# A change to a kernel

A Trainium2 kernel in raw Bass. Each change is traced through the code before it is run; then its result is given, and at the end why.

## The inputs

From the reference program:

~~~python
kernel_name = 'mk_flamingo_gated_d1_seqx_r2_d42bd2'
~~~

The reference program's inputs, by name, type and shape:

~~~text
x: float32 [8, 224, 512]
ctx_1024: float32 [8, 750, 512]
g_xattn: float32 [1]
g_ffn: float32 [1]
L0_xattn_Wq: float32 [512, 512]
L0_xattn_Wkv: float32 [512, 1024]
L0_xattn_Wout: float32 [512, 512]
L0_xattn_gm: float32 [512]
L0_xattn_bm: float32 [512]
L0_xattn_gl: float32 [512]
L0_xattn_bl: float32 [512]
L0_ffn_W_fc: float32 [2048, 512]
L0_ffn_W_proj: float32 [512, 2048]
~~~

## The kernel

This version passes the check below. Parts that the changes do not touch are left out, as marked.

~~~python
from contextlib import ExitStack
import concourse.bass as bass
from concourse import mybir
F32 = mybir.dt.float32
F32R = mybir.dt.float32r
BF16 = mybir.dt.bfloat16
ALU = mybir.AluOpType
ACT = mybir.ActivationFunctionType
AX = mybir.AxisListType
P = 128
EPS = 1e-5
LOWEST = -3.0e38
# ... lines 13 to 15 left out
def flamingo_block(nc, x, ctx_in, g_xattn, g_ffn, Wq, Wkv, Wout, gm, bm, gl, bl, WfcT, WprojT, out):
    B, L, D = x.shape
    T = ctx_in.shape[1]
    F = WfcT.shape[1]
    DH = 64
    HEADS = D // DH
    DC = D // P
    LT = L // 2
    CTX_TILES = 6
    CT = T // CTX_TILES
# ... lines 26 to 28 left out
    PAIRS = HEADS // 2
    QSCALE = float(DH) ** 0.5
    ROWS = [CT] * CTX_TILES + [LT] * 2
    AT = [t * CT for t in range(CTX_TILES)] + [T, T + LT]
# ... lines 33 to 37 left out
    GROUP_AT = [0, 4 * CT, KEYS]
    PASSES = ((0, 0), (0, 1), (1, 0))
    TG = 512
    GROUPS = -(-B * L // TG)
    LAST_TG = B * L - (GROUPS - 1) * TG
    FC = F // P
    assert CT * CTX_TILES == T and CT <= P and HALF <= 512 and D == 512
    assert 0 < LAST_TG <= TG // 2 and DC == 4 and LAST_TG % P == 0 and GROUPS == 4
    TOK = [TG, TG, LAST_TG, TG]
    NT = [n // P for n in TOK]
    T0 = [sum(NT[:g]) for g in range(GROUPS + 1)]
# ... lines 49 to 54 stand in the diff
    keep = ExitStack()
    with keep:
        def sb(stack, name, shape, dt=F32):
            return stack.enter_context(nc.sbuf_tensor(name, shape, dt))
        def sem(name):
            return keep.enter_context(nc.semaphore(name))
        ident = sb(keep, "ident", [P, P])
        ident_b = sb(keep, "ident_b", [P, P], BF16)
        ones = sb(keep, "ones", [P, DH])
        gate_in = sb(keep, "gate_in", [P, 2])
        gate = sb(keep, "gate", [P, 2])
# ... lines 66 to 80 left out
        score = keep.enter_context(nc.psum_tensor("score", [P, 4, 512], F32))
        work = [keep.enter_context(nc.psum_tensor(f"work{i}", [P, 512], F32)) for i in range(2)]
        maxes = keep.enter_context(nc.psum_tensor("maxes", [P, 512], F32))
        heads_out = keep.enter_context(nc.psum_tensor("heads_out", [P, 512], F32))
        a = ExitStack()
        dshift_in = sb(a, "dshift_in", [P, 2, DC, P], F32R)
        sb(a, "spare", [P, 2 * D])
        xin = sb(a, "xin", [P, TILES, D])
        wq = sb(a, "wq", [P, 2, DC, D], F32R)
        wk = sb(a, "wk", [P, 2, DC, D], F32R)
        wv = sb(a, "wv", [P, 2, DC, D], F32R)
# ... lines 92 to 95 left out
        vrow = sb(a, "vrow", [P, D])
        sb(a, "spare2", [P, 4 * L - D])
        vals = sb(a, "vals", [P, TILES, D])
# ... lines 99 to 102 left out
        oT = sb(a, "oT", [P, 2, PAIRS, L], F32R)
        wo = sb(a, "wo", [P, 2, DC, D], F32R)
        xres = sb(a, "xres", [P, 2, D])
        a.close()
        bb = ExitStack()
        zt = sb(bb, "zt", [P, 4, D])
        zT = sb(bb, "zT", [P, 2, DC, TG], F32R)
        wf = sb(bb, "wf", [P, 2, FC, DC * P], F32R)
        neuron = sb(bb, "neuron", [P, 2 * DC * TG])
        wp = sb(bb, "wp", [P, 2, FC, D], F32R)
        relu = sb(bb, "relu", [P, 2, TG])
        h32 = sb(bb, "h32", [P, 2, TG])
# ... lines 115 to 120 stand in the diff
        PIECES = [("up", j) for j in range(EARLY)]
        for j in range(FC):
            PIECES.append(("down", j))
            if j + EARLY < FC:
                PIECES.append(("up", j + EARLY))
        WITH = [range(EARLY + 2 * j, min(EARLY + 2 * j + 2, len(PIECES))) for j in range(FC)]
        assert sum(map(len, WITH)) + EARLY == len(PIECES)
        def stage(n):
            return neuron[:, n % SLOTS * 512:(n % SLOTS + 1) * 512]
        def piece(n, part):
            kind, j = PIECES[n]
            return (wf if kind == "up" else wp)[:, part, j, :]
        def group_rows(d, g):
# ... lines 134 to 142 stand in the diff
            return work[(3 * c + u) % 2]
        def value_bank(t):
            return work[(t + t // VF) % 2]
        def tile_bank(t):
            return score[:, t % 4, :]
        def out_bank(b, i):
            return score[:, i, :] if isinstance(b, int) else work[i]
        def up_bank(j):
            return work[j % 2]
        ident_ready = sem("ident_ready")
# ... lines 153 to 207 left out
        o_done = sem("o_done")
# ... lines 209 to 216 left out
        fin_in = sem("fin_in")
# ... lines 218 to 225 left out
        z_lo = sem("z_lo")
        up_mm = sem("up_mm")
        relu_done = sem("relu_done")
        h_done = sem("h_done")
        h_hi = sem("h_hi")
        h_lo = sem("h_lo")
        down_mm = sem("down_mm")
        y_mm = sem("y_mm")
        y_done = sem("y_done")
        lif = sem("lif")
        spk_done = sem("spk_done")
        spkT_mm = sem("spkT_mm")
        fin_done = sem("fin_done")
# ... lines 239 to 244 left out
        NA = B
# ... lines 246 to 248 left out
        def _(sp):
            def load_tile(b, t):
                sp.dma_start(xin[0:ROWS[t], t, :], tile_src(b, t)).then_inc(x_in[t], 16)
            def load_residual(b, i):
                sp.dma_start(xres[0:LT, i, :], x[b, i * LT:(i + 1) * LT, :]).then_inc(res_in[i], 16)
            def refill(b):
                for g in range(2):
                    sp.wait_ge(tr_done, b * 2 * DC + (g + 1) * DC)
                    for t in range(4 * g, 4 * g + 4):
                        load_tile(b + 1, t)
            def residual(b, last):
                for i in range(2):
                    sp.wait_ge(x1_done[i], b + 2)
                    rows = x1_dram.rearrange("(b i r) d -> b i r d", b=B, i=2)[b, i]
                    sp.dma_start(rows, xres[0:LT, i, :]).then_inc(x1_out[i], 16)
                    sp.wait_ge(x1_out[i], b * 16 + 16)
                    if not last:
                        load_residual(b + 1, i)
            def load_weight(i, w, at):
                sp.dma_start(at, w.rearrange("(k p) n -> p k n", p=P)).then_inc(w_in[i], 16)
            for t in range(4):
                load_tile(0, t)
            for i, v in enumerate((gm, bm, gl, bl)):
                sp.dma_start(vectors[i * DC:(i + 1) * DC, :],
                             v.rearrange("(k p) -> k p", p=P)).then_inc(vec_in, 16)
            load_weight(0, Wkv[:, 0:D], staged[0])
# ... lines 275 to 277 left out
            sp.wait_ge(w_lo[0], 1)
            load_weight(2, Wkv[:, D:2 * D], staged[2])
            sp.wait_ge(w_lo[1], 1)
            load_weight(3, Wout, staged[3])
            sp.dma_start(gate_in[:, 0:1], g_xattn).then_inc(small_in, 16)
            sp.dma_start(gate_in[:, 1:2], g_ffn).then_inc(small_in, 16)
            for i in range(2):
                load_residual(0, i)
            refill(0)
            with sp.Fori(1, NA - 1) as b:
                refill(b)
                residual(b - 1, False)
            def load_z(g):
                sp.dma_start(zt[:, 0:NT[g], :], group_rows(x1_dram, g)).then_inc(zt_in, 16)
            load_z(0)
            residual(NA - 2, False)
            def load_fin(g):
# ... lines 295 to 301 stand in the diff
                kind, j = PIECES[n]
                if n >= SLOTS:
                    sp.wait_ge(fw_lo, n - SLOTS + 1)
                if kind == "up":
                    sp.dma_start(stage(n).rearrange("p (k f) -> p k f", k=DC),
                                 WfcT.rearrange("(k p) (j f) -> j p k f", p=P, f=P)[j]).then_inc(fw_in[n % SLOTS], 16)
                else:
                    sp.dma_start(stage(n), WprojT[j * P:(j + 1) * P, :]).then_inc(fw_in[n % SLOTS], 16)
            sp.wait_ge(kq_mm, NA * 12)
            sp.wait_ge(v_mm, NA * TILES)
            for n in range(SLOTS - 1):
                load_piece(n)
            sp.wait_ge(s_mm, NA * PAIRS * STEPS_S)
# ... lines 315 to 317 left out
            residual(NA - 1, True)
# ... lines 319 to 321 left out
            sp.wait_ge(zt_mm, T0[1])
            load_z(1)
            for g in range(1, GROUPS):
                if g < FINAL:
                    sp.wait_ge(zt_mm, T0[g + 1])
                    load_z(g + 1)
                store_fin(g - 1)
                sp.wait_ge(fin_out, T0[g] * 16)
                load_fin(g)
            store_fin(FINAL)
            sp.wait_ge(fin_out, T0[GROUPS] * 16)
        @block.tensor
        def _(pe):
            def product(bank, lhs, rhs, chunks, passes=PASSES):
                n = 0
                for i, j in passes:
                    for k in range(chunks):
                        mm = pe.matmul(bank, lhs(i, k), rhs(j, k), start=(n == 0),
                                       stop=(n == len(passes) * chunks - 1))
                        n += 1
                return mm
            def transposes(b, g, first=False):
                pe.wait_ge(ln_done, b * TILES + 4 * (g + 1))
                for k in range(DC):
                    if g == 1:
                        pe.wait_ge(xlo_done, b * 2 * DC + (k + 1))
                    elif not first:
                        pe.wait_ge(top_done, b * PAIRS * FOLDS - FOLDS - (2 if k < 2 else 0))
                    for t in range(4 * g, 4 * g + 4):
                        at = AT[t] - GROUP_AT[g]
                        mm = pe.transpose(score[:, k, at:at + ROWS[t]], xin[0:ROWS[t], t, k * P:(k + 1) * P],
                                          ident[0:ROWS[t], 0:ROWS[t]])
                    mm.then_inc(tr_done, 1)
            def keys_queries(b, c, us=range(3), first=False):
                cols = slice(c * P, (c + 1) * P)
                for u in us:
# ... lines 358 to 362 left out
                    elif n == 9:
                        pe.wait_ge(v_lat, b * VL + 1)
                    elif n == 10:
                        pe.wait_ge(v_lat, b * VL + 2)
                    elif n == 11:
                        pe.wait_ge(kq_done, b * 12 + 10)
                    elif n >= 2 or not first:
                        pe.wait_ge(kq_done, b * 12 + (n - 1))
                    bank = kq_bank(c, u)
                    if u < 2:
                        lo, hi = (0, HALF) if u == 0 else (HALF, KEYS)
                        mm = product(bank[:, 0:hi - lo], lambda i, k: wk[:, i, k, cols],
                                     lambda i, k: xT[:, i, k, lo:hi], DC)
                    else:
                        mm = product(bank[:, 0:L], lambda i, k: wq[:, i, k, cols],
                                     lambda i, k: xT[:, i, k, T:KEYS], DC)
                    mm.then_inc(kq_mm, 1)
            def values(b, t):
                if t < 2:
                    pe.wait_ge(kq_done, b * 12 + (7 + t))
                elif t < 4:
                    pe.wait_ge(v_done, b * VF + (t - 1))
                elif t < 6:
                    pe.wait_ge(x1_done[t - 4], b + 1)
                    pe.wait_ge(v_done, b * VF + (t - 1))
                elif t == 6:
# ... lines 389 to 393 left out
            def scores(b, p, half, first=False, last=False):
                s = p % 2
                pe.wait_ge(kq_done, b * 12 + (3 * p + 3))
                n = b * PAIRS + p
                for k in (2 * half, 2 * half + 1):
                    if k >= 2:
                        pe.wait_ge(*((s_copied, n * COPIES + 2) if k == 2 else (top_done, n * FOLDS + 2)))
                    elif p == 3 and last:
                        pe.wait_ge(z_lo, 2 * k + 2)
                    elif p == 3:
                        pe.wait_ge(xlo_done, b * 2 * DC + (3 * DC + 2 * k + 2))
                    elif first:
# ... lines 406 to 408 left out
                    for t in (2 * k, 2 * k + 1):
                        for n_, (i, j) in enumerate(PASSES):
                            for e in range(2):
                                rows = slice(e * DH, (e + 1) * DH)
                                mm = pe.matmul(score[0:ROWS[t], 2 * (k % 2) + e, t % 2 * L:(t % 2 + 1) * L],
                                               kst[rows, s, i, AT[t]:AT[t] + ROWS[t]], qst[rows, s, j, :],
                                               start=(n_ == 0), stop=(n_ == 2))
                    mm.then_inc(s_mm, 1)
            def max_transposes(b, p):
                pe.wait_ge(sub_done, b * HEADS + 2 * p)
                for e in range(2):
                    pe.wait_ge(mx_done, b * HEADS + (2 * p + e + 1))
                    for i in range(2):
                        at = (2 * e + i) * P
                        mm = pe.transpose(maxes[0:LT, at:at + CT], mx[0:CT, e, i * LT:(i + 1) * LT],
                                          ident[0:CT, 0:CT])
                mm.then_inc(mxT_mm, 1)
            def max_rows(b, p):
                pe.wait_ge(qmax_done, b * PAIRS + (p + 1))
                for e in range(2):
                    for i in range(2):
                        n = 2 * e + i
                        mm = pe.transpose(maxes[0:CT, n * LT:(n + 1) * LT],
                                          qmax[0:LT, n:n + 1].to_broadcast([LT, CT]), ident[0:LT, 0:LT])
                mm.then_inc(mxb_mm, 1)
            def attend(b, p, bank=heads_out):
                pe.wait_ge(v_done, b * VF + VF)
                if bank is heads_out:
                    pe.wait_ge(on_done, b * PAIRS + p)
                pe.wait_ge(exp_done, b * HEADS + (2 * p + 2))
                for t in range(TILES):
                    if t >= VF:
                        pe.wait_ge(v_lat, b * VL + (t - VF + 1))
                    for e in range(2):
                        h = 2 * p + e
                        mm = pe.matmul(bank[e * DH:(e + 1) * DH, 0:L], vals[0:ROWS[t], t, h * DH:(h + 1) * DH],
                                       probs[0:ROWS[t], h % 4, t * L:(t + 1) * L],
                                       start=(t == 0), stop=(t == TILES - 1))
                mm.then_inc(pv_mm, 1)
            def totals(b, p, bank=heads_out):
                if bank is heads_out:
                    pe.wait_ge(dsum_done, b * PAIRS + (p + 1))
                else:
                    pe.wait_ge(last_sum, 4)
                for e in range(2):
                    mm = pe.matmul(bank[e * DH:(e + 1) * DH, L:2 * L], ones[0:CT, :],
                                   dsum[0:CT, (2 * p + e) % 4, :], start=True, stop=True)
                mm.then_inc(pv_done, 1)
            def out_projection(b, last):
                pe.wait_ge(o_done, b * PAIRS + PAIRS)
                for i in range(2):
                    if not last:
                        pe.wait_ge(v_done, b * VF + (VF + i + 3))
                    product(out_bank(b, i)[0:LT, :], lambda m, p: oT[:, m, p, i * LT:(i + 1) * LT],
                            lambda k, p: wo[:, k, p, :], PAIRS).then_inc(wo_mm, 1)
            def group_transpose(g, i):
                pe.wait_ge(z_done, T0[g] + (i + 1))
                bank = z_bank(g, i)
                for k in range(DC):
                    mm = pe.transpose(bank[:, k * P:(k + 1) * P], zt[:, i, k * P:(k + 1) * P], ident[:, :])
                mm.then_inc(zt_mm, 1)
            def up(g, j):
                n = TOK[g]
                if g == 0 and j < 2:
                    pe.wait_ge(kq_done, NA * 12 - 1 + j)
                elif j < 2:
                    pe.wait_ge(relu_done, g * FC)
                else:
                    pe.wait_ge(relu_done, g * FC + (j - 1))
                pe.wait_ge(fw_lo, PIECES.index(("up", j)) + 1)
# ... lines 479 to 526 left out
            def last_batch(b):
# ... lines 528 to 540 left out
                for i in range(4):
                    pe.wait_ge(top_done, (b * PAIRS + 2) * FOLDS + (4 if i < 2 else 6))
# ... lines 543 to 555 left out
                attend(b, 3, maxes)
                totals(b, 3, maxes)
                pe.wait_ge(top_done, NA * PAIRS * FOLDS)
                out_projection(b, True)
            def columns(out, w, cols):
                for i in range(DC):
                    at = out[:, i, :]
                    n = 0
                    for m, r in PASSES:
                        for k in range(DC):
                            mm = pe.matmul(at, w[:, m, k, i * P:(i + 1) * P], shift_in[:, r, :, k],
                                           start=(n == 0), stop=(n == len(PASSES) * DC - 1))
                            n += 1
                return mm
            def shift_bank(i):
                return maxes[:, i * 2 * DC:(i + 1) * 2 * DC].rearrange("p (c v) -> p c v", v=2)
# ... lines 572 to 574 left out
            pe.transpose(heads_out[:, 0:4 * DC], vectors[:, :], ident[0:4 * DC, 0:4 * DC]).then_inc(vec_mm, 1)
# ... lines 576 to 595 left out
            product(heads_out[0:LT, :], lambda i, k: dshift_in[:, i, k, 0:LT],
# ... lines 597 to 603 left out
            values(0, 2)
            values(0, 3)
            scores(0, 1, 1)
            pe.wait_ge(w_lo[3], 1)
            pe.wait_ge(v_row, 1)
            with pe.Fori(0, NA - 1) as b:
                batch(b)
            last_batch(NA - 1)
            def group_transposes(g):
                for i in range(NT[g]):
# ... lines 614 to 620 stand in the diff
                pe.wait_ge(h_lo, g * FC + (j + 1))
                if j == 0 and ds[0] == 0:
                    pe.wait_ge(y_done, g * DC)
                pe.wait_ge(fw_lo, PIECES.index(("down", j)) + 1)
                for d in ds:
                    for m, (w, a_) in enumerate(PASSES):
                        mm = pe.matmul(score[:, d, 0:n], wp[:, w, j, d * P:(d + 1) * P], h_part(g, j, a_)[:, 0:n],
                                       start=(j == 0 and m == 0), stop=(j == FC - 1 and m == 2))
                    if j == FC - 1:
                        mm.then_inc(y_mm, 1)
                    elif d == DC - 1:
                        mm.then_inc(down_mm, 1)
            def last_down(at, n, bank):
                if bank == 0:
                    pe.wait_ge(y_done, FINAL * DC + 1)
                d = DC - 1
                for j in range(FC):
                    for m, (w, a_) in enumerate(PASSES):
                        mm = pe.matmul(score[:, bank, 0:n], wp[:, w, j, d * P:(d + 1) * P],
                                       h_part(FINAL, j, a_)[:, at:at + n],
                                       start=(j == 0 and m == 0), stop=(j == FC - 1 and m == 2))
# ... lines 642 to 661 stand in the diff
                    if j == 2:
                        for i in range(2):
                            pe.wait_ge(x1_done[i], NA + 1)
                    if j > 1:
                        up(0, j)
                        down(0, j - 2)
                group_transposes(1)
                down(0, FC - 2)
                down(0, FC - 1)
            def second_group():
                pe.wait_ge(z_lo, T0[2])
                for j in range(FC):
                    up(1, j)
                    if j >= 2:
                        down(1, j - 2)
                    if j == 13:
                        spikes_back(0, 0, 1)
                    if j == 14:
                        spikes_back(0, 2, 3)
                group_transposes(2)
                down(1, FC - 2)
                down(1, FC - 1)
            def third_group():
                pe.wait_ge(z_lo, T0[3])
                for j in range(FC):
# ... lines 687 to 696 stand in the diff
            def final_group():
                pe.wait_ge(z_lo, T0[4])
                for j in range(FC):
# ... lines 700 to 716 stand in the diff
            final_group()
        @block.scalar
        def _(act):
            def copy_scores(b, p, *steps, first=False):
                if not first and steps[0] == 0:
                    act.wait_ge(pv_mm, b * PAIRS + (p - 1))
                    act.wait_ge(dsum_done, b * PAIRS + (p - 1))
                for k in steps:
                    act.wait_ge(s_mm, (b * PAIRS + p) * STEPS_S + (k + 1))
                    r = ROWS[2 * k]
                    for e in range(2):
                        act.activation(probs[0:r, (2 * p + e) % 4, 2 * k * L:(2 * k + 2) * L],
                                       score[0:r, 2 * (k % 2) + e, 0:2 * L], ACT.Copy).then_inc(s_copied, 1)
# ... lines 730 to 734 left out
            def kq_hi_parts(b, c, *us, first=False):
                s = c % 2
                if not first:
                    act.wait_ge(s_mm, b * PAIRS * STEPS_S + (c - 1) * STEPS_S)
                for u in us:
                    act.wait_ge(kq_mm, b * 12 + (3 * c + u + 1))
                    bank = kq_bank(c, u)
                    if u == 0:
                        act.activation(kst[:, s, 0, 0:HALF], bank[:, 0:HALF], ACT.Identity,
                                       bias=shift[:, 0, c, 0:1]).then_inc(kq_hi, 1)
                    elif u == 1:
                        act.activation(kst[:, s, 0, HALF:T], bank[:, 0:T - HALF], ACT.Identity,
                                       bias=shift[:, 0, c, 0:1])
                        act.activation(kst[:, s, 0, T:KEYS], bank[:, T - HALF:KEYS - HALF], ACT.Identity,
                                       bias=shift[:, 0, c, 1:2]).then_inc(kq_hi, 1)
                    else:
                        act.activation(qst[:, s, 0, :], bank[:, 0:L], ACT.Identity,
                                       bias=shift[:, 1, c, 1:2]).then_inc(kq_hi, 1)
            def variances(b, g):
                act.wait_ge(mv_done, b * TILES + 4 * (g + 1))
                act.activation(nmu[:, 4 * g:4 * g + 4], mv[:, 4 * g:4 * g + 4, 0], ACT.Copy, scale=-1.0)
# ... lines 756 to 767 left out
            def copy_values(b, *ts):
                act.wait_ge(pv_mm, b * PAIRS)
                for t in ts:
                    act.wait_ge(v_mm, b * TILES + (t + 1))
                    act.activation(vals[0:ROWS[t], t, :], value_bank(t)[0:ROWS[t], :], ACT.Copy).then_inc(v_done, 1)
            def hi_chunks(b, g, *ks):
                for k in ks:
# ... lines 775 to 778 left out
                    if g == 0:
                        act.activation(xT[:, 0, k, 0:4 * CT], score[:, k, 0:4 * CT], ACT.Copy,
                                       scale=gain[:, 0, k:k + 1]).then_inc(xhi_done, 1)
                    else:
                        act.activation(xT[:, 0, k, 4 * CT:T], score[:, k, 0:2 * CT], ACT.Copy,
                                       scale=gain[:, 0, k:k + 1])
                        act.activation(xT[:, 0, k, T:KEYS], score[:, k, 2 * CT:2 * CT + L], ACT.Copy,
                                       scale=gain[:, 2, k:k + 1]).then_inc(xhi_done, 1)
            def heads_hi(b, p):
                act.wait_ge(on_done, b * PAIRS + (p + 1))
# ... lines 789 to 791 left out
            def group_hi(g, *tiles):
                for i in tiles:
                    act.wait_ge(zt_mm, T0[g] + (i + 1))
                    act.activation(zT[:, 0, :, i * P:(i + 1) * P],
                                   z_bank(g, i).rearrange("p (k r) -> p k r", k=DC),
                                   ACT.Copy).then_inc(z_hi, 1)
            def split_weights(*pieces):
                for n in pieces:
                    act.wait_ge(fw_in[n % SLOTS], 16 * (n // SLOTS + 1))
                    act.activation(piece(n, 0), stage(n), ACT.Copy).then_inc(fw_hi, 1)
            def group_variances(g):
                act.wait_ge(g_mv, T0[g + 1])
                act.activation(nmu[:, 0:4], mv[:, 0:4, 0], ACT.Copy, scale=-1.0)
# ... lines 805 to 810 left out
            def last_batch(b):
# ... lines 812 to 835 left out
                split_weights(4, 5)
                heads_hi(b, 3)
                split_weights(6, 7)
# ... lines 839 to 882 left out
            def split_hi(i, w):
                act.wait_ge(w_in[i], 16)
                act.activation(w[:, 0], staged[i], ACT.Copy,
                               scale=QSCALE if i == 1 else 1.0).then_inc(w_hi, 1)
            def take_shift(i, ready, done):
                act.wait_ge(ready, 1)
                act.activation(shift[:, i], maxes[:, i * 2 * DC:(i + 1) * 2 * DC].rearrange("p (c v) -> p c v", v=2),
                               ACT.Copy).then_inc(done, 1)
            act.wait_ge(const_ready, 4)
            act.wait_ge(vec_mm, 1)
            act.activation(gain[:, :, :], heads_out[:, 0:4 * DC].rearrange("p (v k) -> p v k", v=4),
                           ACT.Copy).then_inc(gain_ready, 1)
            act.wait_ge(gain_ready, 1)
            act.activation(shift_in[:, 0], gain[:, 1::2, :], ACT.Copy).then_inc(shift_hi, 1)
# ... lines 897 to 903 left out
            act.activation(dshift_in[:, 0], dshift[:, :].rearrange("p (k o) -> p k o", o=1).to_broadcast([P, DC, P]),
                           ACT.Copy).then_inc(shift_hi, 1)
# ... lines 906 to 922 left out
            act.activation(vrow[0:LT, :], heads_out[0:LT, :], ACT.Copy).then_inc(v_row, 1)
            split_hi(3, wo)
            act.wait_ge(small_in, 32)
            act.activation(gate[:, :], gate_in[:, :], ACT.Tanh).then_inc(gate_half, 1)
# ... lines 927 to 930 left out
            copy_values(0, 2)
            exponentials(0, 0)
            copy_scores(0, 1, 2, 3, first=True)
            act.wait_ge(v_shift, 1)
            with act.Fori(0, NA - 1) as b:
                batch(b)
            last_batch(NA - 1)
            def relus(g, *js):
                n = TOK[g]
# ... lines 940 to 964 stand in the diff
                        relus(g, j)
# ... lines 966 to 974 stand in the diff
                        group_norm(g + 1)
                group_hi(g + 1, *range(NT[g + 1]))
                take_y(g)
# ... lines 978 to 984 stand in the diff
                    act.activation(neuron[:, d * TG + at:d * TG + at + n], score[:, bank, 0:n],
                                   ACT.Copy).then_inc(y_done, 1)
            act.wait_ge(pv_done, NA * PAIRS)
            for g in range(FINAL):
                group(g)
            final_group()
        @block.vector
        def _(dve):
            def folds(b, p, *steps):
                n = (b * PAIRS + p) * FOLDS
                for k in steps:
                    dve.wait_ge(s_copied, (b * PAIRS + p) * COPIES + (2 * k + 2))
                    r = ROWS[2 * k]
                    for e in range(2):
# ... lines 999 to 1001 left out
                        dve.tensor_tensor(top[0:r, e, :], score[0:r, 2 * (k % 2) + e, 0:2 * L], other,
                                          ALU.max).then_inc(top_done, 1)
            def maxima(b, p):
                n = (b * PAIRS + p) * FOLDS
# ... lines 1006 to 1009 left out
            def query_maxima(b, p):
                dve.wait_ge(mxT_mm, b * PAIRS + (p + 1))
                dve.tensor_reduce(qmax[0:LT, :], maxes[0:LT, :].rearrange("p (j r) -> p j r", r=P)[:, :, 0:CT],
                                  AX.X, ALU.max).then_inc(qmax_done, 1)
            def subtract(b, h):
                dve.wait_ge(mxb_mm, b * PAIRS + (h // 2 + 1))
                e = h % 2
                v = probs[0:CT, h % 4, :].rearrange("p (t l) -> p t l", t=TILES)
                row = maxes[0:CT, e * L:(e + 1) * L].rearrange("p (o l) -> p o l", o=1)
                dve.tensor_tensor(v, v, row.to_broadcast([CT, TILES, L]), ALU.subtract).then_inc(sub_done, 1)
            def kq_lo_parts(b, c, *us):
                s = c % 2
                for u in us:
                    bank = kq_bank(c, u)
                    dve.wait_ge(kq_hi, b * 12 + (3 * c + u + 1))
                    if u < 2:
                        parts = ((0, HALF, 0),) if u == 0 else ((HALF, T, 0), (T, KEYS, 1))
                        at = parts[0][0]
                        for lo, hi, v in parts:
                            ins = dve.scalar_tensor_tensor(kst[:, s, 1, lo:hi], bank[:, lo - at:hi - at],
                                                           shift[:, 0, c, v:v + 1], kst[:, s, 0, lo:hi].bitcast(F32),
                                                           ALU.add, ALU.subtract)
                        ins.then_inc(kq_done, 1)
                    else:
                        dve.scalar_tensor_tensor(qst[:, s, 1, :], bank[:, 0:L], shift[:, 1, c, 1:2],
                                                 qst[:, s, 0, :].bitcast(F32),
                                                 ALU.add, ALU.subtract).then_inc(kq_done, 1)
            def latent_values(b, t):
                dve.wait_ge(pv_mm, b * PAIRS)
                dve.wait_ge(v_mm, b * TILES + (t + 1))
                dve.tensor_tensor(vals[0:LT, t, :], value_bank(t)[0:LT, :], vrow[0:LT, :],
                                  ALU.add).then_inc(v_lat, 1)
            def last_sums(b):
                v = probs[:, 2:4, :]
                dve.wait_ge(exp_done, b * HEADS + HEADS)
                dve.tensor_tensor(top[0:CT], v[0:CT, :, 0:2 * L], v[0:CT, :, 2 * L:4 * L], ALU.add).then_inc(last_sum, 1)
                dve.wait_ge(last_sum, 1)
                dve.tensor_tensor(top[0:CT], top[0:CT], v[0:CT, :, 4 * L:6 * L], ALU.add).then_inc(last_sum, 1)
                dve.wait_ge(last_sum, 2)
                dve.tensor_tensor(top[0:LT], top[0:LT], v[0:LT, :, 6 * L:8 * L], ALU.add).then_inc(last_sum, 1)
                dve.wait_ge(last_sum, 3)
                dve.tensor_tensor(dsum[0:CT, 2:4, :], top[0:CT, :, 0:L], top[0:CT, :, L:2 * L],
                                  ALU.add).then_inc(last_sum, 1)
            def normalise(b, p, bank=heads_out):
                dve.wait_ge(pv_done, b * PAIRS + (p + 1))
                n = b * PAIRS + p
                if p > 0:
                    dve.wait_ge(o_done, n)
                dve.reciprocal(on32[:, :], bank[:, L:2 * L]).then_inc(rden_done, 1)
                dve.wait_ge(rden_done, n + 1)
                dve.tensor_tensor(on32[:, :], bank[:, 0:L], on32[:, :], ALU.mult).then_inc(on_done, 1)
            def heads_lo(b, p):
                dve.wait_ge(ohi_done, b * PAIRS + (p + 1))
                dve.scalar_tensor_tensor(oT[:, 1, p, :], on32[:, :], shift[:, 2, p, 0:1],
                                         oT[:, 0, p, :].bitcast(F32), ALU.add, ALU.subtract).then_inc(o_done, 1)
# ... lines 1065 to 1073 left out
            def lo_chunks(b, g):
                for k in range(DC):
                    dve.wait_ge(xhi_done, b * 2 * DC + (g * DC + k + 1))
                    parts = ((0, 4 * CT, 0),) if g == 0 else ((4 * CT, T, 0), (T, KEYS, 2))
                    at = GROUP_AT[g]
                    for lo, hi, v in parts:
                        ins = dve.scalar_tensor_tensor(xT[:, 1, k, lo:hi], score[:, k, lo - at:hi - at],
                                                       gain[:, v, k:k + 1], xT[:, 0, k, lo:hi].bitcast(F32),
                                                       ALU.mult, ALU.subtract)
                    ins.then_inc(xlo_done, 1)
            def gated_residual(b, i):
                dve.wait_ge(wo_mm, b * 2 + (i + 1))
                dve.wait_ge(res_in[i], b * 16 + 16)
                dve.scalar_tensor_tensor(xres[0:LT, i, :], out_bank(b, i)[0:LT, :], gate[0:LT, 0:1],
                                         xres[0:LT, i, :], ALU.mult, ALU.add).then_inc(x1_done[i], 1)
            def group_moments(g):
# ... lines 1090 to 1092 left out
                dve.wait_ge(g_bn, T0[g + 1])
# ... lines 1094 to 1096 left out
            def group_lo(g, *tiles):
                for i in tiles:
                    dve.wait_ge(z_hi, T0[g] + (i + 1))
                    dve.tensor_tensor(zT[:, 1, :, i * P:(i + 1) * P],
                                      z_bank(g, i).rearrange("p (k r) -> p k r", k=DC),
                                      zT[:, 0, :, i * P:(i + 1) * P].bitcast(F32),
                                      ALU.subtract).then_inc(z_lo, 1)
            def split_weights(*pieces):
                for n in pieces:
                    dve.wait_ge(fw_hi, n + 1)
                    dve.tensor_tensor(piece(n, 1), stage(n), piece(n, 0).bitcast(F32),
                                      ALU.subtract).then_inc(fw_lo, 1)
# ... lines 1109 to 1202 left out
            def split_lo(i, w):
                dve.wait_ge(w_hi, i + 1)
                dve.scalar_tensor_tensor(w[:, 1], staged[i], QSCALE if i == 1 else 1.0, w[:, 0].bitcast(F32),
                                         ALU.mult, ALU.subtract).then_inc(w_lo[i], 1)
# ... lines 1207 to 1246 left out
            dve.tensor_scalar(gate[:, 1:2], gate[:, 1:2], 1.0 / STEPS, None, ALU.mult).then_inc(gate_ready, 1)
            folds(0, 1, 2, 3)
            maxima(0, 1)
            dve.wait_ge(gate_ready, 1)
            dve.wait_ge(v_row, 1)
            dve.wait_ge(v_shift, 1)
            with dve.Fori(0, NA - 1) as b:
                batch(b)
            last_batch(NA - 1)
            def neuron_step(g, u, k):
                if g < FINAL:
                    n = DC * TOK[g] // 2
                    at, cur_at = u * n, 2 * n
# ... lines 1260 to 1266 stand in the diff
                if u == 0 and k == 0:
                    dve.wait_ge(spkT_mm, T0[g])
                if k == 0:
                    dve.wait_ge(y_done, g * DC + ((u + 1) * (DC // 2) if g < FINAL else u + 1))
                dve.wait_ge(lif, g * LIF_OPS + 12 * u + k)
                if u > 0 and k == 0:
                    dve.wait_ge(spk_done, g * 2 + u)
                if k == 0:
                    ins = dve.tensor_scalar(s, y, THRESHOLD, None, ALU.is_gt)
                elif k == 1:
                    ins = dve.scalar_tensor_tensor(nxt, y, BETA, y, ALU.mult, ALU.add)
                elif k == 2:
                    ins = dve.scalar_tensor_tensor(cur, y, THRESHOLD, nxt, ALU.is_gt, ALU.subtract)
                elif k % 3 == 0:
                    ins = dve.scalar_tensor_tensor(s, cur, -THRESHOLD, s, ALU.is_lt, ALU.add)
                elif k % 3 == 1:
                    ins = dve.scalar_tensor_tensor(nxt, cur, -BETA, y, ALU.mult, ALU.add)
                else:
                    ins = dve.scalar_tensor_tensor(cur, cur, -THRESHOLD, nxt, ALU.is_lt, ALU.subtract)
                ins.then_inc(spk_done if k == 12 else lif, 1)
            def neuron_steps(g, lo, hi):
                for n in range(lo, hi):
                    neuron_step(g, n // 13, n % 13)
            def finish(g, *tiles):
# ... lines 1291 to 1300 stand in the diff
            def first_group():
                for j in range(FC):
                    h_lo_part(0, j)
                    split_weights(*WITH[j])
                    if j == MOMENTS[0]:
                        group_moments(1)
                group_lo(1, *range(NT[1]))
            def second_group():
                for j in range(FC):
                    h_lo_part(1, j)
                    if j < 12:
                        neuron_steps(0, 26 * j // 12, 26 * (j + 1) // 12)
                    if j == MOMENTS[1]:
                        group_moments(2)
                    if j == 13:
                        finish(0, 0, 1)
                    if j == 14:
                        finish(0, 2, 3)
                group_lo(2, *range(NT[2]))
            def third_group():
# ... lines 1321 to 1350 stand in the diff
            final_group()
        @block.gpsimd
        def _(pool):
            def denominators(b, p):
                at = 2 * p % 4
                total = dsum[:, at:at + 2, :]
                tile = lambda t: probs[0:ROWS[t], at:at + 2, t * L:(t + 1) * L]
                n = (b * PAIRS + p) * (TILES - 2)
                pool.wait_ge(exp_done, b * HEADS + (2 * p + 2))
                pool.tensor_tensor(total[0:CT], tile(0), tile(1), ALU.add).then_inc(dchain, 1)
                for t in range(2, TILES):
                    pool.wait_ge(dchain, n + (t - 1))
                    pool.tensor_tensor(total[0:ROWS[t]], total[0:ROWS[t]], tile(t),
                                       ALU.add).then_inc(dchain if t < TILES - 1 else dsum_done, 1)
# ... lines 1365 to 1367 left out
            def layer_norm_root(b, g):
                inverse_root(ve_done, b * 2 + (g + 1), root_done, 4 * g, 4 * g + 4)
                pool.wait_ge(root_done, b * 2 + (g + 1))
                pool.tensor_tensor(nmr[:, 4 * g:4 * g + 4], nmu[:, 4 * g:4 * g + 4], rstd[:, 4 * g:4 * g + 4],
                                   ALU.mult).then_inc(rstd_done, 1)
            def group_root(g):
                inverse_root(g_ve, g + 1, g_root, 0, 4)
                pool.wait_ge(g_root, g + 1)
                pool.tensor_tensor(nmr[:, 0:4], nmu[:, 0:4], rstd[:, 0:4], ALU.mult).then_inc(g_rstd, 1)
            def batch(b, last):
# ... lines 1378 to 1381 left out
                else:
                    group_root(0)
                for p in range(1, PAIRS - 1 if last else PAIRS):
                    denominators(b, p)
            pool.memset(ident[:, :], 0.0).then_inc(ident_ready, 1)
            pool.memset(ident_b[:, :], 0.0).then_inc(ident_ready, 1)
            pool.wait_ge(ident_ready, 2)
            for m in (ident, ident_b):
                pool.affine_select(out=m[:, :], in_=m[:, :], compare_op=ALU.not_equal, fill=1.0, base=0,
                                   pattern=[[-1, P]], channel_multiplier=1).then_inc(ident_ready, 1)
            pool.wait_ge(const_ready, 4)
            layer_norm_root(0, 0)
            layer_norm_root(0, 1)
# ... lines 1395 to 1412 stand in the diff
    import numpy as np
    import concourse.bacc as bacc
    from concourse import mybir as mb
    from concourse.bass_utils import run_bass_kernel_spmd
    def laid_out(name):
        a = np.asarray(inputs[name])
        if name in ("g_xattn", "g_ffn"):
            a = np.repeat(a.reshape(1, 1), 128, axis=0)
        elif name.startswith("L0_ffn"):
# ... lines 1422 to 1434 left out
~~~

## The check

Each version is built for the chip and then run in the instruction-level simulator with its race detector on. The run must end, and the outputs must be finite and agree with the reference within bounds. A version can fail by a data race, a semaphore race, a deadlock, NaN or inf, wrong values, a read of memory that it has not written, or a refusal by the build. The simulator fills memory that was never written with NaN and refuses most reads of bytes that still belong to an earlier tile.

## Change 1, to the kernel above

~~~diff
--- before.py
+++ after.py
@@ -49,6 +49,7 @@
     FINAL = GROUPS - 1
     UNITS = [(0, 0, TG, 0), (1, 0, TG, 1), (2, 0, TG, 2), (3, 0, TG // 2, 3), (3, TG // 2, TG // 2, 0)]
     MOMENTS = [11, 11, 8]
+    SMALL = TOK.index(LAST_TG)
     x_flat = x.rearrange("b l d -> (b l) d")
     out_flat = out.rearrange("b l d -> (b l) d")
     x1_dram = nc.dram_tensor("x1_scratch", (B * L, D), F32, kind="Internal").ap()
@@ -115,6 +116,7 @@
         fin = sb(bb, "fin", [P, 4, D])
         hT = sb(bb, "hT", [P, 3, 2, TG], F32R)
         spikes = sb(bb, "spikes", [P, DC * TG], BF16)
+        ysmall = sb(bb, "ysmall", [P, DC * LAST_TG])
         bb.close()
         EARLY = 8
         SLOTS = 8
@@ -134,9 +136,10 @@
             return d[T0[g] * P:T0[g + 1] * P, :].rearrange("(i r) d -> r i d", r=P)
         def z_bank(g, i):
             return score[:, i, :] if g == 0 else (work[0], work[1], maxes, heads_out)[i][:, :]
-        def spike_bank(g, i):
-            bank = (maxes, heads_out, work[0], work[1])[i] if g == FINAL else (maxes, heads_out)[i % 2]
-            return bank[:, 0:D // 2].bitcast(BF16)
+        def spike_bank(n):
+            return (maxes, heads_out)[n % 2][:, 0:D // 2].bitcast(BF16)
+        def y_at(g):
+            return ysmall if g == SMALL else neuron
         def h_part(g, j, part):
             return wf[:, part, j, :] if g == FINAL else hT[:, j % 3, part, 0:TOK[g]]
         def kq_bank(c, u):
@@ -295,7 +298,7 @@
                 sp.dma_start(fin[:, 0:NT[g], :], group_rows(x1_dram, g)).then_inc(fin_in, 16)
             def store_fin(g):
                 for i in range(NT[g]):
-                    sp.wait_ge(fin_done, T0[g] + i + 1)
+                    sp.wait_ge(fin_done, T0[g] + (i + 1 if g < FINAL else 4 + i // 2))
                     rows = out_flat.rearrange("(t r) d -> t r d", r=P)[T0[g] + i]
                     sp.dma_start(rows, fin[:, i, :]).then_inc(fin_out, 16)
             def load_piece(n):
@@ -614,7 +617,7 @@
                     if i < 2:
                         pe.wait_ge(relu_done, g * FC - 1 + i)
                     elif g > 1:
-                        pe.wait_ge(fin_done, T0[g - 1])
+                        pe.wait_ge(fin_done, T0[min(g - 1, SMALL - 1)])
                     group_transpose(g, i)
             def down(g, j, ds=range(DC)):
                 n = TOK[g]
@@ -642,20 +645,26 @@
                 mm.then_inc(y_mm, 1)
             def spikes_back(g, *tiles):
                 n = TOK[g]
-                if g < FINAL:
-                    pe.wait_ge(spk_done, g * 2 + 2)
-                else:
-                    pe.wait_ge(spk_done, FINAL * 2 + (4 if tiles[0] == 0 else 5))
+                pe.wait_ge(spk_done, g * 2 + 2)
+                if g == FINAL - 1:
+                    pe.wait_ge(z_lo, T0[GROUPS])
                 for i in tiles:
-                    if g < FINAL and i >= 2:
-                        pe.wait_ge(fin_done, T0[g] + (i - 1))
-                    elif g == FINAL and i < 2:
-                        pe.wait_ge(fin_done, T0[g])
-                    bank = spike_bank(g, i)
+                    if T0[g] + i >= 2:
+                        pe.wait_ge(fin_done, T0[g] + i - 1)
+                    bank = spike_bank(T0[g] + i)
                     for k in range(DC):
                         mm = pe.transpose(bank[:, k * P:(k + 1) * P], spikes[:, k * n + i * P:k * n + (i + 1) * P],
                                           ident_b[:, :])
                     mm.then_inc(spkT_mm, 1)
+            def unit_back(u):
+                d, at, n, _ = UNITS[u]
+                pe.wait_ge(spk_done, FINAL * 2 + (u + 1))
+                pe.wait_ge(fin_done, T0[FINAL] + u - 1)
+                bank = spike_bank(T0[FINAL] + u)
+                for i in range(n // P):
+                    mm = pe.transpose(bank[:, i * P:(i + 1) * P], spikes[:, d * TG + at + i * P:d * TG + at + (i + 1) * P],
+                                      ident_b[:, :])
+                mm.then_inc(spkT_mm, 1)
             def first_group():
                 pe.wait_ge(z_lo, 4)
                 for j in range(FC):
@@ -687,10 +696,6 @@
                     up(2, j)
                     if j >= 2:
                         down(2, j - 2)
-                    if j == 14:
-                        spikes_back(1, 0, 1)
-                    if j == 15:
-                        spikes_back(1, 2, 3)
                 group_transposes(3)
                 down(2, FC - 2)
                 down(2, FC - 1)
@@ -700,17 +705,30 @@
                     up(3, j)
                     if j >= 2:
                         down(3, j - 2, (0,))
-                    if j == 13:
+                    if j == 4:
+                        spikes_back(1, 0, 1)
+                    if j == 5:
+                        spikes_back(1, 2, 3)
+                    if j == 14:
                         spikes_back(2, 0, 1)
+                for j in range(4):
+                    down(3, j, (1,))
                 down(3, FC - 2, (0,))
+                for j in range(4, 8):
+                    down(3, j, (1,))
                 down(3, FC - 1, (0,))
-                for d in (1, 2):
-                    for j in range(FC):
-                        down(3, j, (d,))
+                for j in range(8, FC):
+                    down(3, j, (1,))
+                for j in range(FC):
+                    down(3, j, (2,))
+                    if j == 1:
+                        unit_back(0)
                 last_down(0, TG // 2, 3)
+                unit_back(1)
                 last_down(TG // 2, TG // 2, 0)
-                spikes_back(3, 0, 1)
-                spikes_back(3, 2, 3)
+                unit_back(2)
+                unit_back(3)
+                unit_back(4)
             first_group()
             second_group()
             third_group()
@@ -940,25 +958,28 @@
                 for j in js:
                     act.wait_ge(up_mm, g * FC + (j + 1))
                     if j < 2:
-                        act.wait_ge(h_done, g * FC)
+                        act.wait_ge(h_hi, g * FC)
                     else:
-                        act.wait_ge(h_done, g * FC + (j - 1))
+                        act.wait_ge(h_hi, g * FC + (j - 1))
                     act.activation(relu[:, j % 2, 0:n], up_bank(j)[:, 0:n], ACT.Relu).then_inc(relu_done, 1)
-            def h_hi_part(g, j):
+            def squares(g, j):
                 n = TOK[g]
-                act.wait_ge(h_done, g * FC + (j + 1))
+                act.wait_ge(relu_done, g * FC + (j + 1))
+                act.wait_ge(h_lo, g * FC + max(j - 1, 0))
+                act.activation(h32[:, j % 2, 0:n], relu[:, j % 2, 0:n], ACT.Square).then_inc(h_done, 1)
                 if g < FINAL and j < 3:
                     act.wait_ge(y_mm, g * DC)
                 elif g < FINAL:
                     act.wait_ge(down_mm, g * (FC - 1) + (j - 2))
-                act.activation(h_part(g, j, 0), h32[:, j % 2, 0:n], ACT.Copy).then_inc(h_hi, 1)
+                act.activation(h_part(g, j, 0), relu[:, j % 2, 0:n], ACT.Square).then_inc(h_hi, 1)
             def take_y(g):
                 n = TOK[g]
-                act.wait_ge(spk_done, g * 2)
+                if g != SMALL:
+                    act.wait_ge(spk_done, g * 2)
                 act.wait_ge(fw_lo, len(PIECES))
                 for d in range(DC):
                     act.wait_ge(y_mm, g * DC + (d + 1))
-                    act.activation(neuron[:, d * n:(d + 1) * n], score[:, d, 0:n], ACT.Copy).then_inc(y_done, 1)
+                    act.activation(y_at(g)[:, d * n:(d + 1) * n], score[:, d, 0:n], ACT.Copy).then_inc(y_done, 1)
             def group(g):
                 for j in range(FC):
                     if g > 0 or j > 1:
@@ -966,9 +987,11 @@
                     elif j == 0:
                         relus(g, 0, 1)
                         act.wait_ge(wo_mm, NA * 2)
-                    h_hi_part(g, j)
                     if g == 0:
-                        split_weights(*WITH[j])
+                        split_weights(*WITH[j][:1])
+                    squares(g, j)
+                    if g == 0:
+                        split_weights(*WITH[j][1:])
                     if j == MOMENTS[g] + 1:
                         group_variances(g + 1)
                     if j == MOMENTS[g] + 3:
@@ -978,7 +1001,7 @@
             def final_group():
                 for j in range(FC):
                     relus(FINAL, j)
-                    h_hi_part(FINAL, j)
+                    squares(FINAL, j)
                 act.wait_ge(spk_done, FINAL * 2)
                 for u, (d, at, n, bank) in enumerate(UNITS):
                     act.wait_ge(y_mm, FINAL * DC + (u + 1))
@@ -1260,7 +1283,7 @@
                 else:
                     d, off, n, _ = UNITS[u]
                     at, cur_at = d * TG + off, DC * TG
-                y = neuron[:, at:at + n]
+                y = y_at(g)[:, at:at + n]
                 cur = neuron[:, cur_at:cur_at + n]
                 nxt = neuron[:, cur_at + n:cur_at + 2 * n]
                 s = spikes[:, at:at + n]
@@ -1291,10 +1314,18 @@
                 dve.wait_ge(fin_in, g * 16 + 16)
                 for i in tiles:
                     dve.wait_ge(spkT_mm, T0[g] + (i + 1))
-                    dve.scalar_tensor_tensor(fin[:, i, :], spike_bank(g, i), gate[:, 1:2], fin[:, i, :], ALU.mult,
+                    dve.scalar_tensor_tensor(fin[:, i, :], spike_bank(T0[g] + i), gate[:, 1:2], fin[:, i, :], ALU.mult,
                                              ALU.add).then_inc(fin_done, 1)
+            def finish_unit(u):
+                d, at, n, _ = UNITS[u]
+                dve.wait_ge(fin_in, FINAL * 16 + 16)
+                dve.wait_ge(spkT_mm, T0[FINAL] + (u + 1))
+                f = fin[:, at // P:(at + n) // P, d * P:(d + 1) * P]
+                dve.scalar_tensor_tensor(f, spike_bank(T0[FINAL] + u)[:, 0:n].rearrange("p (i r) -> p i r", r=P),
+                                         gate[:, 1:2], f, ALU.mult, ALU.add).then_inc(fin_done, 1)
             def h_lo_part(g, j):
                 n = TOK[g]
+                dve.wait_ge(h_done, g * FC + (j + 1))
                 dve.wait_ge(h_hi, g * FC + (j + 1))
                 dve.tensor_tensor(h_part(g, j, 1), h32[:, j % 2, 0:n], h_part(g, j, 0).bitcast(F32),
                                   ALU.subtract).then_inc(h_lo, 1)
@@ -1321,30 +1352,34 @@
                 for j in range(FC):
                     h_lo_part(2, j)
                     if j < MOMENTS[2]:
-                        neuron_steps(1, 2 * j, 2 * j + 2)
+                        neuron_steps(1, 3 * j // 2, 3 * (j + 1) // 2)
                     elif j == MOMENTS[2]:
                         group_moments(3)
-                    elif j < 14:
-                        neuron_steps(1, 2 * j - 2, 2 * j)
-                    if j == 14:
-                        finish(1, 0, 1)
-                    if j == 15:
-                        finish(1, 2, 3)
+                    else:
+                        neuron_steps(1, 12 + (j - 9), 12 + (j - 8))
                 group_lo(3, *range(NT[3]))
             def final_group():
                 for j in range(FC):
                     h_lo_part(3, j)
-                    if j < 12:
-                        neuron_steps(2, 26 * j // 12, 26 * (j + 1) // 12)
-                    if j == 13:
+                    if j < 4:
+                        n = 19 + 7 * j // 4
+                        neuron_steps(1, n, 19 + 7 * (j + 1) // 4)
+                    if j in (5, 6):
+                        finish(1, 2 * j - 10, 2 * j - 9)
+                    if 6 <= j < 14:
+                        neuron_steps(2, 26 * (j - 6) // 8, 26 * (j - 5) // 8)
+                    if j == 14:
                         finish(2, 0, 1)
-                n = 13 * (len(UNITS) - 1)
-                neuron_steps(3, 0, n + 7)
-                finish(3, 0)
-                neuron_steps(3, n + 7, n + 10)
-                finish(3, 1)
-                neuron_steps(3, n + 10, n + 13)
-                finish(3, 2, 3)
+                neuron_steps(3, 0, 17)
+                finish_unit(0)
+                neuron_steps(3, 17, 31)
+                finish_unit(1)
+                neuron_steps(3, 31, 13 * 3 + 5)
+                finish_unit(2)
+                neuron_steps(3, 13 * 3 + 5, 13 * 4 + 5)
+                finish_unit(3)
+                neuron_steps(3, 13 * 4 + 5, 13 * 5)
+                finish_unit(4)
             first_group()
             second_group()
             third_group()
@@ -1395,18 +1430,8 @@
             with pool.Fori(0, NA - 1) as b:
                 batch(b, False)
             batch(NA - 1, True)
-            def squares(g, j):
-                n = TOK[g]
-                pool.wait_ge(relu_done, g * FC + (j + 1))
-                pool.wait_ge(h_lo, g * FC + max(j - 1, 0))
-                pool.tensor_tensor(h32[:, j % 2, 0:n], relu[:, j % 2, 0:n], relu[:, j % 2, 0:n],
-                                   ALU.mult).then_inc(h_done, 1)
-            pool.wait_ge(o_done, NA * PAIRS)
-            for g in range(GROUPS):
-                for j in range(FC):
-                    squares(g, j)
-                    if g < FINAL and j == MOMENTS[g] + 2:
-                        group_root(g + 1)
+            for g in range(1, GROUPS):
+                group_root(g)
 _ORDER = ["x", "ctx_1024", "g_xattn", "g_ffn", "L0_xattn_Wq", "L0_xattn_Wkv", "L0_xattn_Wout", "L0_xattn_gm",
           "L0_xattn_bm", "L0_xattn_gl", "L0_xattn_bl", "L0_ffn_W_fc", "L0_ffn_W_proj"]
 def kernel(**inputs):
~~~

### Trace

1. Hunks in order.
- `SMALL = TOK.index(LAST_TG)`.
- New SBUF buffer `ysmall`.
- `spike_bank(n)` is indexed by global tile and uses only `maxes`/`heads_out`; `y_at` is new.
- `store_fin` uses other `fin_done` values for the final group.
- `group_transposes` has another `fin_done` bound.
- `spikes_back` has new waits; `unit_back` is new.
- `spikes_back(1)` moves from the third group to the final group. In the final group the d=1 products are interleaved with d=0.
- ACT takes `squares` (h32, h_done) from Pool and makes the high part from `relu`. `relus` waits on `h_hi`.
- `take_y` writes `ysmall` for group 2. `split_weights` is divided around `squares`.
- DVE gets `y_at`, `finish_unit`, a wait on `h_done` and a new step schedule.
- Pool loses `squares` and the `o_done` wait, leaving bare `group_root` calls.

2. Shapes. `spikes_back(2, 0, 1)` and `finish(2, 0, 1)` cover the whole small group, so LAST_TG=256, TOK=[512,512,256,512], NT=[4,4,2,4], T0=[0,4,8,10,14], SMALL=2. FC=16: `j == 15` was used, and the step schedules end there.

3. Does `ysmall` fit? Phase bb in bytes per partition: zt 8192, zT 16384, wf 65536, neuron 16384, wp 65536, relu 4096, h32 4096, fin 8192, hT 12288, spikes 4096, sum 204800. ysmall adds 4*256*4=4096, giving 208896. About 208 KiB is usable by the Trainium skill's SBUF page, leaving about 4,000 for `keep`. Its printed items are 512+256+256+8+8=1040. Lines 66 to 80 are left out. Other names that live through both phases (such as mv, nmu, rstd, nmr, gain, shift) are small, but the total cannot be formed. This stays a small open risk.

4. ACT `squares`, group 0. `relus(0,0,1)` runs, then `wait_ge(wo_mm, NA*2)`, then a split, then `squares(0,0)`. Does h32 lose the old guard `o_done, NA*PAIRS`? `out_projection` itself waits for `o_done` b*4+4, so wo_mm=NA*2 implies it. It also implies dsum_done through `totals`, so Pool's own reads are covered. Closed.

5. h32 and relu reuse. h32[j%2] is read by `h_lo_part(j-2)`; `h_lo >= g*FC+max(j-1,0)` covers j=2 (1), j=9 (8), j=15 (14), and at j=0 of a later group all earlier ones. relu[j%2] is read only by the two Squares of j-2. `h_hi >= g*FC+j-1` marks the second, which follows the first on ACT, a strict FIFO queue by the Trainium skill's TensorE page. The Squares wait on `relu_done`. DVE reads h32 after both h_done and h_hi. All these ACT self-waits refer to earlier instructions. Closed.

6. High part target. hT[j%3] is held by `down_mm` or `y_mm` as before. The DVE read of j-3's high part is covered by h_lo>=j-1. In the final group it writes wf[:,0,j,:], which `up(3,j)` read; `relus` waited up_mm for that j. Closed.

7. Split order. At j=0 ACT splits piece 8 before squares. Its refill needs fw_lo>=1, supplied before group 0. In general piece 8+2j needs fw_lo>=2j+1, and DVE has supplied 8+2j. No cycle.

8. Pool. `group_root(1..3)` wait on g_ve 2, 3, 4. Could rstd be overwritten early? `group_variances(g+1)` on ACT comes after `group_norm(g)`, and the root waits for the later statistics. The inner lines of `inverse_root` are left out but unchanged. The removed waits protected h32, not rstd.

9. `group_transposes(3)`, tiles 2 and 3, writes maxes/heads_out after fin_done>=T0[min(2,1)]=4, so finish(0) has read them. `spikes_back(1)` comes later, after PE's `z_lo >= 14` at the start of the final group. So z readers of these banks have finished. Would the old bound of 8 be needed? No, since group 1's spikes are not in the banks yet.

10. Group 1 back. DVE steps: third group j=0..7 gives 0..11, j=9..15 gives 12..18. Final j=0..3 covers 19..25 (bounds 19,20,22,24,26). PE at j=4 waits spk_done 4, then tiles 4 and 5 wait fin_done 3 and 4. At j=5 tile 6 waits 5 and tile 7 waits 6. DVE supplies these at j=5 after `h_lo_part(3,5)`, whose up product PE issued before that wait. DVE j=6 needs spkT 7, 8 and up(3,6); PE reaches both. Closed.

11. SP. load_z(3) precedes store_fin(1), so delaying finish(1) does not starve group 3. load_fin(2) follows fin_out 8*16, and finish(2) runs at DVE j=14. No cycle.

12. Group 2 neuron. y is ysmall[0:1024]; cur is neuron[1024:1536], nxt [1536:2048]. Does this hit group 1's live y in neuron[0:2048]? Step (2,0,0) waits spkT_mm 8, lif 48, so all group 1 steps have ended. `take_y(2)` without spk_done touches only ysmall, which no earlier group used. Reads wait y_done 10 and 12. Final y writes wait spk_done 6, after group 2's cur reads. Closed.

13. Group 2 spikes. DVE finishes 26 steps by j=13. PE at j=14 waits spk_done 6, then fin_done 7 and 8, both available. finish(2) gives 10.

14. Interleaved d=1. `down(3,0,(1,))` has no y_done wait of its own, but bank 1 was read under y_done<=12, waited at d=0, j=0. Banks 0 and 1 hold separate accumulation groups. y_mm still rises d=0, d=1, d=2, then the halves: 13 to 17, matching UNITS. `last_down` into bank 0 waits y_done 13.

15. Units. unit_back(u) waits spk_done 7+u and fin_done 9+u. Bank (10+u)%2 was last used by index 8+u, whose finish is count 9+u. DVE order:
- steps 0..16 need y_done 14, then unit 0;
- 17..30 need 15, then unit 1;
- 31..43 need 16, then unit 2;
- 44..56 need 17, then unit 3;
- 57..64, then unit 4.

PE gives unit_back(0) at d=2, j=1. It gives unit_back(1) after the first `last_down` (y_mm 16) and the rest after y_mm 17. DVE at finish_unit(1) has spk_done 8 and fin_done 11, so PE proceeds; unit_back(4) needs fin_done 13 from unit 2. No cycle. Scratch that changes size at unit 3 (nxt at 2304 over old cur) waits spk_done at k=0.

16. Layout. A unit has n=512 or 256: four or two bf16 transposes into `bank[:, i*P..]`, within 512 bf16 columns. `f` has shape [P,4,128] or [P,2,128] at features d*128, matching. DVE's bf16 PSUM read is legal and has one PSUM tensor input. Stores: tiles 0, 1 wait 14 (units 0..3), tiles 2, 3 wait 15. Unit 4 writes only fin[:,2:4]. Correct.

17. Values. Square of relu equals the old product up to rounding; the Trainium skill gives square a budget of 1 ULP, and the low part takes the difference from h32.

18. Weighing: the riskiest new accesses are group 2's scratch in `neuron`, closed by `dve.wait_ge(spkT_mm, T0[g])`, and the unit banks, closed by `pe.wait_ge(fin_done, T0[FINAL] + u - 1)`. The only remaining doubt is unseen space in `keep`. The forecast is a pass.

Verdict before the run: it passes the check (chance of passing: 88 in 100).

### Result

The version passed the check. It also gave the right result on a Trainium2 chip.

## Why change 1 passed

A near version deadlocked:

~~~text
DeadlockException: Deadlock detected!
simulate(): machine quiescent with 21 timeline(s) still parked — deadlock:
  Core 0: DVE waits for PE, PE waits for DVE.
  The program has branches, so an instruction said to be still to come may never run.
  Core 0: DVE is stuck at I-6342 (EventSemaphore, just before kernel.py:1298): spkT_mm (Sem208) is 6 and must be >= 8. PE I-3599 (Matmult, kernel.py:656) would add 1, but comes 3 instructions after I-3596, where PE is stuck; 8 more instructions would add to it.
  Core 0: PE is stuck at I-3596 (Matmult, kernel.py:656): fi
~~~

From that version to this one:

~~~diff
--- before.py
+++ after.py
@@ -706,7 +706,7 @@
                     if j >= 2:
                         down(3, j - 2, (0,))
+                    if j == 4:
+                        spikes_back(1, 0, 1)
                     if j == 5:
-                        spikes_back(1, 0, 1)
-                    if j == 6:
                         spikes_back(1, 2, 3)
                     if j == 14:
@@ -1365,10 +1365,9 @@
                         n = 19 + 7 * j // 4
                         neuron_steps(1, n, 19 + 7 * (j + 1) // 4)
-                    elif j in (6, 7):
-                        finish(1, 2 * j - 12, 2 * j - 11)
-                    elif j < 14:
-                        i = j - 4 if j < 6 else j - 6
-                        neuron_steps(2, 26 * i // 8, 26 * (i + 1) // 8)
-                    elif j == 14:
+                    if j in (5, 6):
+                        finish(1, 2 * j - 10, 2 * j - 9)
+                    if 6 <= j < 14:
+                        neuron_steps(2, 26 * (j - 6) // 8, 26 * (j - 5) // 8)
+                    if j == 14:
                         finish(2, 0, 1)
                 neuron_steps(3, 0, 17)
~~~

The easiest place to break is the handshake that closes group 1 before group 2's neuron steps. In `neuron_step`, `if u == 0 and k == 0: dve.wait_ge(spkT_mm, T0[g])` holds step (2,0,0) until `spkT_mm` is 8. PE raises it to 7 and 8 in `spikes_back(1, 2, 3)`, where tile 6 first waits for `fin_done` 4+2-1=5, the count that `finish(1, 0, 1)` begins to supply.

The near version ran `neuron_steps(2, 0, 3)` at j=4 and `finish(1, 0, 1)` only at j=6. DVE therefore parked at j=4 needing 8. PE had transposed tiles 4 and 5 (count 6) and parked before tile 6. The message shows exactly `spkT_mm` "is 6 and must be >= 8", with the increment on the fourth of tile 6's transposes. The name of PE's wait is cut off at "fi"; by the code it is `fin_done`.

In the passing version, `if j in (5, 6): finish(1, 2 * j - 10, 2 * j - 9)` stands before `if 6 <= j < 14: neuron_steps(2, ...)`, so both finishes precede the first group 2 step. The PE calls moved one j earlier to meet them. By the code, that move alone would not cure the cycle (not run). The deciding rule comes from the code: a count must not be awaited ahead, in one engine's order, of what its producer needs.

The trace in hindsight. Step 10 decided it: it walks PE's waits for tiles 4 to 7 (`fin_done` 3, 4, 5, 6) against DVE's j=5 and j=6. Step 12 names the wait at which the near version stuck, `spkT_mm` 8, but tests it for overwriting rather than for a cycle. 

The result settles step 3's open space: 208896 bytes plus `keep` fitted. Left-out lines carried part of step 7 (DVE's early splits), step 8 (`inverse_root`, the norms) and step 12 (the `lif` value 48 needs `LIF_OPS`); the pass agrees with them.

To carry over. When the work of two neuron groups is rescheduled on DVE, check that the first step of the later group, which waits for the earlier group's last `spkT_mm`, stands after every `finish` whose `fin_done` PE needs to reach that count.
